# A change to a kernel

A Trainium2 kernel in raw Bass. Each change is traced through the code before it is run; then its result is given, and at the end why.

## The inputs

From the reference program:

~~~python
kernel_name = 'mk_flamingo_gated_d2_seqx_r8_cdb7c4'
~~~

The reference program's inputs, by name, type and shape:

~~~text
x: float32 [64, 128, 128]
ctx_1024: float32 [64, 120, 128]
mask_BxS2_if1: int32 [64, 120]
g_xattn: float32 [2]
g_ffn: float32 [2]
L0_xattn_ln_gamma: float32 [128]
L0_xattn_ln_beta: float32 [128]
L0_xattn_W_in: float32 [128, 1024]
L0_xattn_W_out: float32 [1024, 128]
L0_xattn_b_out: float32 [128]
L0_ffn_Wg_s: float32 [256, 128]
L0_ffn_Wu_s: float32 [256, 128]
L0_ffn_Wd_s: float32 [128, 256]
L0_ffn_Wg: float32 [8, 256, 128]
L0_ffn_Wu: float32 [8, 256, 128]
L0_ffn_Wd: float32 [8, 128, 256]
L0_ffn_Wr: float32 [8, 128]
L0_ffn_rb: float32 [8]
L1_xattn_Wq: float32 [128, 1024]
L1_xattn_bq: float32 [1024]
L1_xattn_Wk: float32 [128, 1024]
L1_xattn_bk: float32 [1024]
L1_xattn_Wv: float32 [128, 1024]
L1_xattn_bv: float32 [1024]
L1_xattn_Wo: float32 [1024, 128]
L1_xattn_bo: float32 [128]
L1_ffn_gate_w: float32 [8, 128]
L1_ffn_correction_bias: float32 [8]
L1_ffn_Wg: float32 [8, 128, 64]
L1_ffn_Wu: float32 [8, 128, 64]
L1_ffn_Wd: float32 [8, 64, 128]
L1_ffn_Wg_s: float32 [128, 64]
L1_ffn_Wu_s: float32 [128, 64]
L1_ffn_Wd_s: float32 [64, 128]
~~~

## The kernel

This version passes the check below. Parts that the changes do not touch are left out, as marked.

~~~python
from contextlib import ExitStack
import concourse.bass as bass
from concourse import mybir
F32 = mybir.dt.float32
F32R = mybir.dt.float32r
I32 = mybir.dt.int32
ALU = mybir.AluOpType
ACT = mybir.ActivationFunctionType
AX_X = mybir.AxisListType.X
B, S, D = 64, 128, 128
SC = 120
H, DH = 16, 64
# ... lines 13 to 15 left out
G = B // NB
T = NB * S
TC = NB * SC
E = 8
# ... lines 20 to 35 left out
L0B_LATE = 2
QM = 5
KT_EARLY = 5
XB = 256
REGION = B * S + XB
XN = B * S * 2 // XB + E
N_DUMP = 11
X_TRIP, X_RING = 12, 4
X_TRIPS = XN // X_TRIP
NT = XN + 5
DUMP = 100
ROWS = E * REGION + (DUMP + 2 - B * S * 2 // XB) * XB
A_JOBS = {"L0A": 2 + MT, "KT": 2 * NB, "F0": 3, "F0K": 3 + 2 * NB, "XF": 1, "X": 2 * X_TRIP, "QA": 2 + 2 * QM,
          "QB": 2 * (MT - QM), "L1": BLK + 2 * NB - D_HALVES, "R1": 1, "F1": U1}
D_JOBS = {"L0A": 2 * NB, "Q": 1, "L0B": BLK + 2 * NB, "F0": 2, "F0K": 2, "F0Y": 1, "X": 2 * X_TRIP, "XL": 1,
          "QA": QM - 2, "QB": 2 * NB - QM + 2 + EARLY, "L1": BLK - EARLY + D_HALVES, "F1": U1 + 2 * (U1 - 1) + 1}
M_JOBS = {"KT": 2, "L0B": 1, "F0": 1, "F0K": 3, "F0Y": 1, "L1": 1, "R1": 1}
LN1 = {"stat": NB, "aggr": NB, "rstd": 2}
RAISED = {
    "N": {"stat": 2 * NB, "aggr": 2 * NB, "rstd": 9, "xn0": 2 * NB, "x_in": 16, "c_in": 16},
    "L0A": {"vsq": NB, "kn2": NB, "qsq": MT, "nrm": 1, "hi": 2, "lo": 2},
    "KT": {"vs": NB, "nrm": 7, "logs": 2},
    "Q": {"scr": 16, "xb": 1},
    "L0B": LN1 | {"xn1": NB, "tanh": BLK, "zq_in": 16 * BLK // RING, "ab_in": 32 * NB},
    "F0": {"gate": 1},
# ... lines 61 to 67 stand in the diff
    "QB": {"rmax": 2 * EARLY},
    "L1": LN1 | {"xn3": NB, "rmax": 2 * (BLK - EARLY), "exp": BLK, "rsum": BLK, "pnorm": BLK},
    "R1": {"lo": 1, "gate1": 1, "route1": 20},
    "F1": {"out": 16, "added": 3 * 2 * (U1 - 1)},
}
RAISED["F0K"] = RAISED["F0"] | RAISED["KT"]
for _s in ("XF",):
    RAISED[_s] = {}
for _s in RAISED:
    RAISED[_s] = RAISED[_s] | {"a_full": A_JOBS.get(_s, 0), "a_done": A_JOBS.get(_s, 0),
                               "d_full": D_JOBS.get(_s, 0), "d_done": D_JOBS.get(_s, 0),
                               "m_full": M_JOBS.get(_s, 0), "m_done": M_JOBS.get(_s, 0)}
SECTIONS = [
    (1, [("N", 0), ("L0A", 0), ("KT", 0), ("Q", 0)]),
    (G - 1, [("N", 1), ("L0B", 0), ("L0A", 1), ("F0K", 0), ("Q", 1), ("F0Y", 0), ("W", 0)]),
    (1, [("L0B", G - 1), ("F0", G - 1), ("F0Y", G - 1), ("W", G - 1), ("RT", 0), ("XF", 0)]),
    (X_TRIPS, [("X", 0)]),
    (1, [("XL", 0), ("G", 0), ("QA", 0), ("QB", 0)]),
    (G - 1, [("G", 1), ("L1", 0), ("QA", 1), ("R1", 0), ("QB", 1), ("F1", 0)]),
    (1, [("L1", G - 1), ("R1", G - 1), ("F1", G - 1)]),
]
OPEN, ATTN0, ROUTED, EXPERTS, TURN, ATTN1, CLOSE = range(len(SECTIONS))
def raised(stages, sem):
    return sum(RAISED[s].get(sem, 0) for s, _ in stages)
for _trips, _stages in SECTIONS:
# ... lines 93 to 112 left out
    def __call__(self, sem, k=0):
        n = self.so_far(sem) + k
        each = raised(self.stages, sem)
        return self.t * each + n if self.trips > 1 and each else n
def run_stages(eng, programs):
    for section, (trips, stages) in enumerate(SECTIONS):
        if trips == 1:
            for n, (stage, d) in enumerate(stages):
                programs.get(stage, nothing)(d, At(section, n, 0))
        else:
            with eng.Fori(0, trips) as t:
                for n, (stage, d) in enumerate(stages):
                    programs.get(stage, nothing)(t + d, At(section, n, t))
# ... lines 126 to 131 left out
def kt_job(at, j):
    if at.stage() == "KT":
        return j
    return 1 + j if j < KT_EARLY else 3 + j
def g0_job(at, half):
    return (1 + KT_EARLY if at.stage() == "F0K" else 1) + half
# ... lines 138 to 157 left out
def flamingo_kernel(nc, x, ctx_in, mask, g_xattn, g_ffn, ln_gamma, ln_beta, w_in, w_out, b_out,
                    w0g, w0u, w0d, w0r, r0b, wq, bq, wk, bk, wv, bv, wo, bo,
                    w1r, c1b, w1g, w1u, w1d, w1gs, w1us, w1ds, out, scratch):
    with ExitStack() as ctx:
        def sb(name, shape, dt=F32):
            return ctx.enter_context(nc.sbuf_tensor(name, shape, dt))
        def sem(name):
            return ctx.enter_context(nc.semaphore(name))
# ... lines 166 to 193 left out
        before = sb("before", [128, E, E])
# ... lines 195 to 197 left out
        zeros = sb("zeros", [128, D])
        passed = sb("passed", [128, 4])
# ... lines 200 to 219 left out
        xn = {k: sb(f"xn_{k}", [128, NB, D]) for k in ("L0A", "F0", "L1")}
# ... lines 221 to 250 left out
        xs_in = sb("xs_in", [128, X_RING, 2, D])
        ws = sb("ws", [128, X_RING, 3, I0])
        xsT = sb("xsT", [128, 2, XB])
        ys_sb = sb("ys_sb", [128, X_RING, 2, D])
        hid_x = pT_hid[:].rearrange("p (r h t) -> p r h t", r=4, h=2)
        table = sb("table", [128, 2, NT], I32)
        ends = sb("ends", [128, E], I32)
# ... lines 258 to 295 left out
        n_blocks = sb("n_blocks", [128, E])
        blocks_before = sb("blocks_before", [128, E + 1])
        shift = sb("shift", [128, E + 1])
        expert_of = sb("expert_of", [128, NT])
        row_of = sb("row_of", [128, NT])
        cw1 = sb("cw1", [128, NB, E])
        PA = ctx.enter_context(nc.psum_tensor("PA", [128, A_BANKS, 512], F32))
        PD = ctx.enter_context(nc.psum_tensor("PD", [128, D_BANKS, 512], F32))
        PM = ctx.enter_context(nc.psum_tensor("PM", [128, 512], F32))
        w_proj = sem("w_proj")
        w_attn0 = sem("w_attn0")
        w_small = sem("w_small")
        w_ffn0 = sem("w_ffn0")
        w_attn1 = sem("w_attn1")
        w_ffn1 = sem("w_ffn1")
        const = sem("const")
        w_hi, w_lo = sem("w_hi"), sem("w_lo")
        hi_ready, lo_ready = sem("hi_ready"), sem("lo_ready")
        gated = sem("gated")
        scaled = sem("scaled")
        bvb = sem("bvb")
        bias1_full = sem("bias1_full")
        a_full, a_done = sem("a_full"), sem("a_done")
        d_full, d_done = sem("d_full"), sem("d_done")
        m_full, m_done = sem("m_full"), sem("m_done")
# ... lines 321 to 327 stand in the diff
        ys_stored = [sem(f"ys_stored{i}") for i in range(X_RING)]
        ys_last = sem("ys_last")
        g_loaded, y_loaded, comb, back_ready = sem("g_loaded"), sem("y_loaded"), sem("comb"), sem("back_ready")
        stat, aggr, rstd = sem("stat"), sem("aggr"), sem("rstd")
        xn0_ready, xn1_ready, xn2_ready, xn3_ready = sem("xn0_ready"), sem("xn1_ready"), sem("xn2_ready"), sem("xn3_ready")
        vsq_ready, kn2_ready = sem("vsq_ready"), sem("kn2_ready")
        qsq_ready = sem("qsq_ready")
        nrm, logs, scr_written = sem("nrm"), sem("logs"), sem("scr_written")
        zq_loaded = [sem(f"zq_loaded{i}") for i in range(RING)]
        ab_loaded = [sem(f"ab_loaded{i}") for i in range(2)]
        vs_ready, tanh_ready = sem("vs_ready"), sem("tanh_ready")
        xb_ready = sem("xb_ready")
        mask_ready = sem("mask_ready")
        rmax, exp_ready, rsum, pnorm = sem("rmax"), sem("exp_ready"), sem("rsum"), sem("pnorm")
        route, gate_ready, route1, gate1_ready = sem("route"), sem("gate_ready"), sem("route1"), sem("gate1_ready")
        added = sem("added")
        out_written = sem("out_written")
        x_g = x.rearrange("(g b) s d -> g s b d", b=NB)
        c_g = ctx_in.rearrange("(g b) s d -> g s b d", b=NB)
        out_g = out.rearrange("(g b) s d -> g s b d", b=NB)
        mask_g = mask.rearrange("(g b) s -> g (b s)", b=NB)
        xs = nc.dram_tensor("xs", (ROWS, D), F32, kind="Internal").ap()
        w0_all = nc.dram_tensor("w0_all", (E + 1, 128, 3, I0), F32, kind="Internal").ap()
        ys = nc.dram_tensor("ys", ((XN + 2) * XB, D), F32, kind="Internal").ap()
        x2_kept = nc.dram_tensor("x2_kept", (G, 128, NB, D), F32, kind="Internal").ap()
        pos_kept = nc.dram_tensor("pos_kept", (G, 128, 2 * NB), F32, kind="Internal").ap()
        sc_kept = nc.dram_tensor("sc_kept", (G, 128, 2, NB), F32, kind="Internal").ap()
# ... lines 355 to 372 left out
        def _(sp):
# ... lines 374 to 398 left out
            def s_q(g, at):
# ... lines 400 to 406 left out
                if at.section == OPEN:
                    for part, src in enumerate((w0g, w0u, w0d.rearrange("p u h d -> p u (h d)"))):
                        sp.dma_start(w0_all[:, :, part, :].rearrange("e p n -> p e n"), src).then_inc(w0_joined, 16)
# ... lines 410 to 417 left out
            zero_rows = zeros[:].unsqueeze(1).broadcast_to([128, 2, D])
# ... lines 419 to 438 left out
            def s_rt(g, at):
                sp.wait_ge(table_ready, at("table", 17))
                sp.wait_ge(moved, 1 + G)
                for e in range(E):
                    end = sp.value_load(ends[0:1, e:e + 1], min_val=0, max_val=ROWS - XB)
                    sp.dma_start(xs[bass.ds(end, XB), :].rearrange("(r p) d -> p r d", r=2), zero_rows).then_inc(padded, 16)
                sp.wait_ge(padded, 16 * (E + N_DUMP))
            def load_rows(entry, k):
                row = sp.value_load(table[0:1, 0, entry], min_val=0, max_val=ROWS - XB)
                sp.dma_start(xs_in[:, k % X_RING, :, :], xs[bass.ds(row, XB), :].rearrange("(r p) d -> p r d", r=2)
                             ).then_inc(xs_loaded[k % X_RING], 16)
            def store_rows(entry, k, done):
                sp.dma_start(ys_b[entry].rearrange("r p d -> p r d"), ys_sb[:, k % X_RING, :, :]).then_inc(done, 16)
            ys_b = ys.rearrange("(n r p) d -> n r p d", r=2, p=128)
            def s_xf(g, at):
                for k in range(3):
                    load_rows(slice(k + 2, k + 3), k)
            def s_x(g, at):
                for j in range(X_TRIP):
                    k = at.t * X_TRIP + j
                    sp.wait_ge(a_full, at("a_full", 2 * j - 2))
                    load_rows(bass.ds(k + 5, 1), j + 3)
                    sp.wait_ge(d_done, at("d_done", 2 * j))
                    store_rows(k, j - 2, ys_stored[(j - 2) % X_RING])
            def s_xl(g, at):
                sp.wait_ge(d_done, at("d_done", 1))
                for k in (XN - 2, XN - 1):
                    store_rows(k + 2, k, ys_last)
# ... lines 467 to 472 stand in the diff
                    sp.wait_ge(comb, at("comb"))
                    sp.wait_ge(mask_ready, at("mask"))
                    sp.wait_ge(a_done, at("a_done"))
                sp.dma_start(posg[:], pos_kept[g]).then_inc(g_loaded, 16)
                sp.dma_start(scg[:], sc_kept[g]).then_inc(g_loaded, 16)
                sp.dma_start(xg[:], x2_kept[g]).then_inc(g_loaded, 16)
                sp.dma_start(c_raw[:], c_g[g]).then_inc(craw_loaded, 16)
                sp.dma_start(mask_in[:], mask_g[g].rearrange("(a n) -> a n", a=1).broadcast_to([128, TC])).then_inc(mask_loaded, 16)
            def s_f1(g, at):
                sp.wait_ge(d_done, at("d_done", D_JOBS["F1"]))
                sp.dma_start(out_g[g], x3[:]).then_inc(out_written, 16)
            run_stages(sp, {"N": s_n, "L0A": s_l0a, "Q": s_q, "L0B": s_l0b, "W": s_w, "RT": s_rt, "XF": s_xf, "X": s_x,
                            "XL": s_xl, "G": s_g, "F1": s_f1})
            sp.wait_ge(out_written, 16 * G + 16)
            sp.wait_ge(scr_written, 16 * G)
        @block.gpsimd
        def _(pool):
            for tile, value in ((ident, 0.0), (causal, 0.0), (head_of, 0.0), (before, 1.0), (before4, 1.0),
                                (eps4, LN_EPS), (minus_half, -0.5), (w1d_sb, 0.0), (n2, 1.0)):
                pool.memset(tile[:], value).then_inc(const, 1)
            pool.memset(x3[:], 0.0).then_inc(out_written, 16)
            pool.wait_ge(const, 9)
            pool.affine_select(out=ident[:], in_=ident[:], compare_op=ALU.not_equal, fill=1.0, base=0,
                               pattern=[[-1, 128]], channel_multiplier=1).then_inc(const, 1)
            pool.affine_select(out=causal[:], in_=causal[:], compare_op=ALU.is_ge, fill=MASKED, base=0,
                               pattern=[[-1, SC]], channel_multiplier=1).then_inc(const, 1)
            pool.wait_ge(const, 11)
            by_head = head_of[:].rearrange("p g c -> p (g c)")
            pool.memset(by_head[0:64, 0::32 + 2], 1.0).then_inc(const, 1)
            pool.wait_ge(const, 12)
            pool.memset(by_head[64:128, 1::32 + 2], 1.0).then_inc(const, 1)
            pool.wait_ge(const, 13)
            pool.affine_select(out=before[:], in_=before[:], compare_op=ALU.is_ge, fill=0.0, base=-1,
                               pattern=[[1, E], [-1, E]], channel_multiplier=0).then_inc(const, 1)
            pool.affine_select(out=before4[:], in_=before4[:], compare_op=ALU.is_ge, fill=0.0, base=-1,
                               pattern=[[1, E // 2], [-1, E // 2]], channel_multiplier=0).then_inc(const, 1)
            pool.memset(earlier[:], 1.0).then_inc(const, 1)
            pool.memset(ones[:], 1.0).then_inc(const, 1)
            pool.memset(zeros[:], 0.0).then_inc(const, 1)
            pool.memset(below[:], 1.0).then_inc(const, 1)
            for e in range(E + 1):
                pool.memset(first_row[:, e:e + 1], float(e * REGION)).then_inc(const, 1)
            pool.memset(ys_sb[:], 0.0).then_inc(const, 1)
            pool.memset(ws[:, X_RING - 1, 2, :], 0.0).then_inc(const, 1)
# ... lines 517 to 524 stand in the diff
            pool.affine_select(out=below[:], in_=below[:], compare_op=ALU.is_ge, fill=0.0, base=-1,
                               pattern=[[1, E + 1], [-1, E]], channel_multiplier=0).then_inc(const, 1)
            pool.iota(expert_no[:], pattern=[[1, E + 1]], base=0, channel_multiplier=0,
                      allow_small_or_imprecise_dtypes=True).then_inc(const, 1)
            pool.iota(ramp[:], pattern=[[XB, B * S // XB]], base=0, channel_multiplier=0,
                      allow_small_or_imprecise_dtypes=True).then_inc(const, 1)
            pool.iota(block_no[:], pattern=[[1, NT]], base=-2, channel_multiplier=0,
                      allow_small_or_imprecise_dtypes=True).then_inc(const, 1)
            pool.wait_ge(const, N_CONST - 2)
            for k in range(2):
                pool.memset(block_no[:, k:k + 1], float(DUMP + k)).then_inc(const, 1)
            def rstd_of(at, k, n, src, dst, parts=128):
                pool.tensor_tensor(rst[0:parts, dst, :], src, eps4[0:parts, :], ALU.add).then_inc(rstd, 1)
                pool.wait_ge(rstd, at("rstd", k + 1))
                pool.tensor_tensor(rst[0:parts, dst, :], rst[0:parts, dst, :], minus_half[0:parts, :], ALU.pow).then_inc(rstd, 1)
            def p_n(g, at):
                if at.section == OPEN:
                    input_norms(at)
            def input_norms(at):
                pool.wait_ge(aggr, at("aggr", NB))
                rstd_of(at, 0, 2, mv[:, 0:NB, 1], 0)
                pool.wait_ge(rstd, at("rstd", 2))
                pool.tensor_tensor(rst[:, 1, :], rst[:, 0, :], rst[:, 0, :], ALU.mult).then_inc(rstd, 1)
                pool.wait_ge(rstd, at("rstd", 3))
                pool.tensor_tensor(rst[:, 1, :], rst[:, 1, :], mv[:, 0:NB, 1], ALU.mult).then_inc(rstd, 1)
# ... lines 550 to 558 left out
            def p_l0a(g, at):
# ... lines 560 to 562 left out
            def scale_values(at):
                pool.wait_ge(nrm, at("nrm", 7))
                for b in range(NB):
                    pool.wait_ge(a_full, at("a_full", kt_job(at, 2 * b + 1) + 1))
                    val = v_sb[:, b, :].rearrange("p (h d) -> p h d", h=H)
                    pool.tensor_tensor(val, val, rkh[:, b * H:(b + 1) * H].unsqueeze(2).broadcast_to([SC, H, DH]),
                                       ALU.mult).then_inc(vs_ready, 1)
            def p_kt(g, at):
                scale_values(at)
            def p_q(g, at):
                if at.section == ATTN0:
                    pool.wait_ge(d_done, at.coming("F0Y")("d_done", 1))
                pool.wait_ge(scaled, 2)
                pool.wait_ge(x_loaded, at("x_in"))
                pool.tensor_tensor(x1[:], x_in[:], bias0_sb[:].unsqueeze(1).broadcast_to([128, NB, D]), ALU.add).then_inc(xb_ready, 1)
            def p_l0b(g, at):
                if at.section == ATTN0:
                    input_norms(at.before())
                p_ln(at, 5)
            def p_w(g, at):
                pool.wait_ge(place, at("place"))
                pool.tensor_tensor(passed[:, 0:1], zeros[:, 0:1], zeros[:, 0:1], ALU.add)
                for k in range(2):
                    for b in range(NB):
                        pool.indirect_dma_start(xs, bass.IndirectOffsetOnAxis(pos[:, k * NB + b:k * NB + b + 1], 0),
# ... lines 588 to 608 stand in the diff
                pool.tensor_tensor(passed[:, 1:2], zeros[:, 0:1], zeros[:, 0:1], ALU.add)
                for k in range(2):
                    for b in range(NB):
                        pool.indirect_dma_start(yg[:, k, b, :], None, ys,
                                                bass.IndirectOffsetOnAxis(pos_y[:, k * NB + b:k * NB + b + 1], 0)).then_inc(y_loaded, 16)
            def combine(at):
                pool.wait_ge(y_loaded, at("y_in", 16 * 2 * NB))
                pool.wait_ge(g_loaded, at("g_in", 48))
                if at.section == ATTN1:
                    pool.wait_ge(xn2_ready, at("xn2"))
                for k in range(2):
                    pool.tensor_tensor(yg[:, k, :, :], yg[:, k, :, :], scg[:, k, :].unsqueeze(2).broadcast_to([128, NB, D]),
                                       ALU.mult).then_inc(comb, 1)
                pool.wait_ge(comb, at("comb", 1))
                pool.tensor_tensor(xc[:], xg[:], yg[:, 0, :, :], ALU.add).then_inc(comb, 1)
                pool.wait_ge(comb, at("comb", 3))
                pool.tensor_tensor(xc[:], xc[:], yg[:, 1, :, :], ALU.add).then_inc(comb, 1)
            def p_g(g, at):
                if at.section == TURN:
                    pool.wait_ge(ys_last, 32)
                    for k in range(X_RING):
                        pool.wait_ge(ys_stored[k], 16 + 16 * XN // X_RING)
                if at.section == TURN:
                    gather(at)
                    combine(at)
                    p_ln(at, 7)
            def p_qa(g, at):
                pool.wait_ge(scaled, 7)
                pool.wait_ge(m_done, at("m_done"))
                pool.wait_ge(comb, at("comb"))
                pool.tensor_tensor(x2[:], xc[:], bias1_sb[:].unsqueeze(1).broadcast_to([128, NB, D]), ALU.add).then_inc(xb_ready, 1)
            def p_l1(g, at):
                for n in range(BLK):
                    blk = er[:, n % RING, 0:HB * SC].rearrange("p (h k) -> p h k", h=HB)
                    pool.wait_ge(rsum, at("rsum", n + 1))
                    pool.tensor_tensor(blk, blk, rrc[:, n % RING, :].unsqueeze(2).broadcast_to([128, HB, SC]),
                                       ALU.mult).then_inc(pnorm, 1)
                    if n == 1 and at.section == ATTN1:
                        gather(at.before())
                    if n == 6 and at.section == ATTN1:
                        combine(at.before())
                    if n == 13 and at.section == ATTN1:
                        p_ln(at.before(), 7)
# ... lines 652 to 658 stand in the diff
            act.wait_ge(w_small, N_SMALL)
            nc.scalar.activation(gates[:], gates_in[:], ACT.Tanh).then_inc(gated, 1)
            act.wait_ge(w_proj, 16 * (4 + 2 * 2))
            for hi, lo, whole in PARTS:
                nc.scalar.activation(hi, whole, ACT.Copy).then_inc(w_hi, 1)
            def bank(at, k):
                act.wait_ge(a_full, at("a_full", k + 1))
                return PA[:, at.bank("a_done", A_BANKS, k), :]
            def inputs(at, k, **norm):
                width, hi, whole = ((T, xT[:], x_all), (TC, cT.rearrange("p b k -> p (b k)"), c_all))[k]
                src = bank(at, k)[:, 0:width]
                func = ACT.Identity if norm else ACT.Copy
                nc.scalar.activation(hi, src, func, **norm).then_inc(hi_ready, 1)
                nc.scalar.activation(whole, src, func, **norm).then_inc(a_done, 1)
            def a_l0a(g, at):
                if at.after("L0B"):
                    act.wait_ge(d_done, at.before()("d_done", s_job(BLK - RING + 1) + 1))
                for k in range(2):
                    inputs(at, k, bias=beta_sb[:, 0:1], scale=gamma_sb[:, 0:1])
                def square(b):
                    act.wait_ge(d_done, at("d_done", 2 * b + 2))
                    if b >= 1:
                        act.wait_ge(kn2_ready, at("kn2", b))
                    nc.scalar.activation(vsq[:], v_sb[:, b, :], ACT.Square).then_inc(vsq_ready, 1)
# ... lines 683 to 733 left out
                            row = er[:, n % RING, i * SC:(i + 1) * SC]
                            last = nc.scalar.activation(row, row, ACT.Exp, bias=nmx[:, n % RING, i:i + 1], scale=DH ** -0.5,
                                                        accum_out=rsm[:, n % RING, i:i + 1])
                        last.then_inc(exp_ready, 1)
                    if T_LAG <= s < BLK + T_LAG:
                        n = s - T_LAG
                        nc.scalar.activation(pT[:, n % P_RING, :, :], bank(at, t_job(n))[0:SC, :].rearrange(
                            "p (h q) -> p h q", h=HB), ACT.Copy).then_inc(a_done, 1)
                    if s >= AV_LAG + 2 * D_HALVES and (s - AV_LAG) % 2 == 0:
                        k = (s - AV_LAG) // 2
                        nc.scalar.activation(oT[:, k % 2, :, :], bank(at, ot_job(k)).rearrange("p (m q) -> p m q", m=NB),
                                             ACT.Copy).then_inc(a_done, 1)
            def a_f0(g, at):
                with_kt = at.stage() == "F0K"
                nc.scalar.activation(xTf, bank(at, 0), ACT.Copy).then_inc(a_done, 1)
                if with_kt:
                    for j in range(KT_EARLY - 1):
                        keys(at, kt_job(at, j), j)
                    log_norms(at)
                    keys(at, kt_job(at, KT_EARLY - 1), KT_EARLY - 1)
                for half in range(2):
                    nc.scalar.activation(sg[:, half, :], bank(at, g0_job(at, half)), ACT.Silu).then_inc(a_done, 1)
                act.wait_ge(m_done, at("m_done", M_JOBS[at.stage()]))
                nc.scalar.activation(gth[:], lgt[:], ACT.Tanh, scale=0.5).then_inc(gate_ready, 1)
# ... lines 758 to 767 stand in the diff
            def a_r1(g, at):
                nc.scalar.activation(cx_hi, bank(at, 0), ACT.Copy)
                nc.scalar.activation(xTf1, bank(at, 0), ACT.Copy).then_inc(a_done, 1)
            def a_f1(g, at):
                if at.after("R1"):
                    gate1(at.before())
                for j in range(U1):
                    if j >= 2:
                        act.wait_ge(d_done, at("d_done", u1_job(j - 2) + 1))
                    parts = 64 if j == 0 else 128
                    nc.scalar.activation(sg[0:parts, j % 2, :], bank(at, j)[0:parts, :], ACT.Silu).then_inc(a_done, 1)
            run_stages(act, {"L0A": a_l0a, "KT": a_kt, "F0K": a_f0, "L0B": a_l0b, "F0": a_f0, "XF": a_xf, "X": a_x, "QA": a_qa,
                             "QB": a_qb, "L1": a_l1, "R1": a_r1, "F1": a_f1})
        @block.vector
        def _(dve):
            for k, (hi, lo, whole) in enumerate(PARTS):
                dve.wait_ge(w_hi, k + 1)
                nc.vector.tensor_tensor(lo, whole, hi.bitcast(F32), ALU.subtract).then_inc(w_lo, 1)
            dve.wait_ge(const, N_CONST)
            dve.wait_ge(gated, 1)
            dve.wait_ge(w_attn0, 16)
            nc.vector.tensor_scalar(wout_sb[:], wout_sb[:], gates[:, 0:1], 0.5, ALU.mult, ALU.mult).then_inc(scaled, 1)
            nc.vector.tensor_scalar(bias0_sb[:], bias0_sb[:], gates[:, 0:1], None, ALU.mult).then_inc(scaled, 1)
            nc.vector.tensor_scalar(bias1_sb[:], bias1_sb[:], gates[:, 1:2], None, ALU.mult).then_inc(scaled, 1)
# ... lines 792 to 794 left out
            def scale_rest():
# ... lines 796 to 803 left out
                nc.vector.tensor_tensor(bias1_sb[:], PM[:, 0:D], bias1_sb[:], ALU.add).then_inc(scaled, 1)
            def bank(at, k):
                dve.wait_ge(d_full, at("d_full", k + 1))
# ... lines 807 to 818 left out
            def input_norms(at, step):
# ... lines 820 to 825 left out
                if step == 2:
                    dve.wait_ge(rstd, at("rstd", 7))
                    normalise(x_in, xn["L0A"], 0, 3, 128, xn0_ready)
# ... lines 829 to 841 left out
            def v_l0a(g, at):
                if at.section == OPEN:
                    lower_parts(at)
                def key_norms(b):
                    dve.wait_ge(vsq_ready, at("vsq", b + 1))
                    nc.vector.tensor_reduce(nw[0:SC, 1, b * H:(b + 1) * H],
                                            vsq[:].rearrange("p (h d) -> p h d", h=H), AX_X, ALU.add).then_inc(kn2_ready, 1)
                for j in range(2 * NB):
# ... lines 850 to 853 left out
                    if j == 1 and at.after("L0B"):
                        dve.wait_ge(moved, at("moved", 1))
# ... lines 856 to 868 left out
            def norm_roots(at):
# ... lines 870 to 876 left out
                nc.vector.scalar_tensor_tensor(qrow[:, 1, :], nw2[:, 0, :], 1.5, rn0[:, 0, :], ALU.add, ALU.mult).then_inc(nrm, 1)
                nc.vector.scalar_tensor_tensor(rkh[:], nw2[0:SC, 1, :], 1.5, rn0[0:SC, 1, :], ALU.add, ALU.mult).then_inc(nrm, 1)
                nc.vector.tensor_scalar(zk[:], lg2[0:SC, 1, :], 0.25, -HALF_LOG_COS_EPS, ALU.mult, ALU.add).then_inc(nrm, 1)
# ... lines 880 to 883 left out
            def residual(at, src, dst):
                dve.wait_ge(xb_ready, at("xb"))
                dve.wait_ge(m_full, at("m_full", 1))
                nc.vector.tensor_tensor(dst[:], PM[:].rearrange("p (b d) -> p b d", b=NB), src[:], ALU.add).then_inc(m_done, 1)
# ... lines 888 to 891 left out
            def v_l0b(g, at):
                dve.wait_ge(scaled, 3)
                for s in range(BLK + 4):
                    if s < BLK:
                        dve.wait_ge(tanh_ready, at("tanh", s + 1))
                        nc.vector.scalar_tensor_tensor(pT[:, s % P_RING, :, :].rearrange("p h q -> p (h q)"),
                                                       er[0:SC, s % RING, :], 1.0, bank(at, s_job(s))[0:SC, :],
                                                       ALU.add, ALU.mult).then_inc(d_done, 1)
# ... lines 900 to 906 left out
                if at.section == ATTN0:
                    lower_parts(at.coming("L0A"))
                residual(at, x1, x1)
                row_stats(at, 0, x1, 2 * NB, 128)
            def v_qa(g, at):
# ... lines 912 to 916 left out
                nc.vector.tensor_tensor(maskb, maskb, causal[:].unsqueeze(1).broadcast_to([128, NB, SC]),
                                        ALU.add).then_inc(mask_ready, 1)
# ... lines 919 to 934 left out
            def masked_scores(at, n):
# ... lines 936 to 939 left out
                nc.vector.tensor_tensor(blk, bank(at, s1_job(n))[:, 0:HB * SC].rearrange("p (h k) -> p h k", h=HB),
                                        maskb[:, n * HB // H, :].unsqueeze(1).broadcast_to([128, HB, SC]),
                                        ALU.add).then_inc(d_done, 1)
# ... lines 943 to 970 left out
            def places(at):
                dve.wait_ge(table_ready, 17)
# ... lines 973 to 979 left out
                nc.vector.tensor_reduce(back[:], above[:], AX_X, ALU.add).then_inc(back_ready, 1)
# ... lines 981 to 990 left out
            def ranks(done, name, at, k, scores, tri, n, beats, ties):
# ... lines 992 to 1001 left out
                nc.vector.tensor_reduce(rank[:, :, 0:n], beats, AX_X, ALU.add).then_inc(done, 1)
# ... lines 1003 to 1006 left out
            def router0(at):
                dve.wait_ge(gate_ready, at("gate"))
                nc.vector.tensor_scalar(prob[:], gth[:], 0.5, 0.5, ALU.mult, ALU.add).then_inc(route, 1)
# ... lines 1010 to 1012 left out
            def router1(at):
                dve.wait_ge(gate1_ready, at("gate1", 1))
                nc.vector.tensor_scalar(prob1[:], gth1[:], 0.5, 0.5, ALU.mult, ALU.add).then_inc(route1, 1)
                dve.wait_ge(route1, at("route1", 1))
                nc.vector.tensor_tensor(biased[:], prob1[:], c1b_sb[:].unsqueeze(1).broadcast_to([128, NB, E]),
                                        ALU.add).then_inc(route1, 1)
                dve.wait_ge(route1, at("route1", 2))
                nc.vector.tensor_tensor(gsum[:], pairs[:, :, :, 0], pairs[:, :, :, 1], ALU.add).then_inc(route1, 1)
# ... lines 1021 to 1028 left out
            def router1_experts(at):
# ... lines 1030 to 1032 left out
                nc.vector.tensor_reduce(wsum[:], wsel[:], AX_X, ALU.add).then_inc(route1, 1)
                dve.wait_ge(route1, at("route1", 17))
                nc.vector.tensor_scalar(wrec[:], wsum[:], 1e-20, 1 / ROUTE_SCALE, ALU.add, ALU.mult).then_inc(route1, 1)
# ... lines 1036 to 1041 left out
            def v_f0(g, at):
                with_kt = at.stage() == "F0K"
                if at.after("L0B"):
                    dve.wait_ge(moved, at("moved", 1))
# ... lines 1046 to 1049 left out
                nc.vector.tensor_tensor(lgt[:], PM[:, 0:NB * E].rearrange("p (b e) -> p b e", b=NB),
                                        r0b_sb[:].unsqueeze(1).broadcast_to([128, NB, E]), ALU.add).then_inc(m_done, 1)
# ... lines 1052 to 1058 left out
            def v_f0y(g, at):
                router0(at)
                dve.wait_ge(kept, at("kept", 16))
                nc.vector.tensor_tensor(x2[:], bank(at, 0).rearrange("p (b d) -> p b d", b=NB), x1[:], ALU.add).then_inc(d_done, 1)
                dve.wait_ge(m_full, at("m_full", 1))
                nc.vector.tensor_tensor(spot[:], PM[:, 0:NB * E].rearrange("p (b e) -> p b e", b=NB),
                                        start_row[:].unsqueeze(1).broadcast_to([128, NB, E]), ALU.add).then_inc(place, 1)
                dve.wait_ge(place, at("place", 1))
                nc.vector.tensor_tensor(start_row[:], start_row[:], PM[:, NB * E:NB * E + E], ALU.add).then_inc(m_done, 1)
# ... lines 1068 to 1073 left out
                nc.vector.tensor_reduce(picked[:].rearrange("p k b -> p (k b)"), pick[:].rearrange("p k b e -> p (k b) e"),
                                        AX_X, ALU.add).then_inc(place, 1)
# ... lines 1076 to 1080 left out
            def v_rt(g, at):
                n = at("table")
                nc.vector.tensor_tensor(count[:], start_row[:], first_row[:, 0:E], ALU.subtract).then_inc(table_ready, 1)
                dve.wait_ge(table_ready, n + 1)
                full = room[:, 0:E * (B * S // XB)].rearrange("p (e n) -> p e n", e=E)
                nc.vector.tensor_tensor(full, count[:].unsqueeze(2).broadcast_to([128, E, B * S // XB]),
                                        ramp[:].unsqueeze(1).broadcast_to([128, E, B * S // XB]), ALU.is_gt).then_inc(table_ready, 1)
                dve.wait_ge(table_ready, n + 2)
                nc.vector.tensor_reduce(n_blocks[:], full, AX_X, ALU.add).then_inc(table_ready, 1)
                dve.wait_ge(table_ready, n + 3)
                lower = room[:, 512:512 + (E + 1) * E].rearrange("p (i j) -> p i j", i=E + 1)
                nc.vector.tensor_tensor(lower, below[:], n_blocks[:].unsqueeze(1).broadcast_to([128, E + 1, E]), ALU.mult).then_inc(table_ready, 1)
                dve.wait_ge(table_ready, n + 4)
                nc.vector.tensor_reduce(blocks_before[:], lower, AX_X, ALU.add).then_inc(table_ready, 1)
                dve.wait_ge(table_ready, n + 5)
                nc.vector.scalar_tensor_tensor(shift[:], blocks_before[:], float(-XB), first_row[:], ALU.mult, ALU.add).then_inc(table_ready, 1)
                past = room[:, 0:NT * E].rearrange("p (n e) -> p n e", n=NT)
                nc.vector.tensor_tensor(past, block_no[:].unsqueeze(2).broadcast_to([128, NT, E]),
                                        blocks_before[:, 1:E + 1].unsqueeze(1).broadcast_to([128, NT, E]), ALU.is_ge).then_inc(table_ready, 1)
                dve.wait_ge(table_ready, n + 7)
                nc.vector.tensor_reduce(expert_of[:], past, AX_X, ALU.add).then_inc(table_ready, 1)
                dve.wait_ge(table_ready, n + 8)
                mine = room[:, 1024:1024 + NT * (E + 1)].rearrange("p (n e) -> p n e", n=NT)
                nc.vector.tensor_tensor(mine, expert_of[:].unsqueeze(2).broadcast_to([128, NT, E + 1]),
                                        expert_no[:].unsqueeze(1).broadcast_to([128, NT, E + 1]), ALU.is_equal).then_inc(table_ready, 1)
                dve.wait_ge(table_ready, n + 9)
                nc.vector.tensor_tensor(mine, mine, shift[:].unsqueeze(1).broadcast_to([128, NT, E + 1]), ALU.mult).then_inc(table_ready, 1)
                dve.wait_ge(table_ready, n + 10)
                nc.vector.tensor_reduce(row_of[:], mine, AX_X, ALU.add).then_inc(table_ready, 1)
                dve.wait_ge(table_ready, n + 11)
                nc.vector.scalar_tensor_tensor(row_of[:], block_no[:], float(XB), row_of[:], ALU.mult, ALU.add).then_inc(table_ready, 1)
                dve.wait_ge(table_ready, n + 12)
                nc.vector.tensor_copy(table[:, 0, :], row_of[:]).then_inc(table_ready, 1)
                nc.vector.tensor_copy(table[:, 1, :], expert_of[:]).then_inc(table_ready, 1)
                nc.vector.tensor_copy(ends[:], start_row[:]).then_inc(table_ready, 1)
                nc.vector.tensor_tensor(step_of[:, 1:E], shift[:, 1:E], shift[:, 0:E - 1], ALU.subtract).then_inc(table_ready, 1)
                nc.vector.tensor_scalar(step_of[:, 0:1], shift[:, 0:1], float(-2 * XB), None, ALU.add).then_inc(table_ready, 1)
                scale_rest()
            def v_x(g, at):
                for j in range(X_TRIP):
# ... lines 1121 to 1123 left out
                    k = (j - 1) % X_RING
                    dve.wait_ge(ys_stored[k], at("ys_out", 16 + 16 * ((j - 1) // X_RING + (k >= 2))))
                    nc.vector.tensor_copy(ys_sb[:, k, :, :], bank(at, 2 * j + 1)[:, 0:2 * D].rearrange("p (r d) -> p r d", r=2)).then_inc(d_done, 1)
            def v_xl(g, at):
                k = (XN - 1) % X_RING
                dve.wait_ge(ys_stored[k], at("ys_out", 16))
# ... lines 1130 to 1135 left out
            def v_f1(g, at):
                for u in range(U1 + 1):
# ... lines 1138 to 1142 left out
                    if u == 1:
# ... lines 1144 to 1148 left out
                        nc.vector.tensor_tensor(x3[:], y, x3[:], ALU.add).then_inc(d_done, 1)
                    if u >= 2:
                        for part in range(2):
                            dve.wait_ge(d_done, at("d_done", y1_job(u - 2, part if u > 2 else 0) + 1))
                            y = bank(at, y1_job(u - 1, part)).rearrange("p (b e d) -> p b e d", b=2, e=2)
                            for r in range(2):
                                e = 2 * (u - 2) + r
                                for b in range(2):
                                    tile = x3[:, 2 * part + b, :]
                                    step = nc.vector.scalar_tensor_tensor(tile, y[:, b, r, :], cw1[:, 2 * part + b, e:e + 1],
                                                                          tile, ALU.mult, ALU.add)
# ... lines 1160 to 1164 left out
            run_stages(dve, {"N": v_n, "L0A": v_l0a, "KT": v_kt, "Q": v_q, "L0B": v_l0b, "F0": v_f0, "F0K": v_f0, "F0Y": v_f0y,
                             "RT": v_rt, "X": v_x, "XL": v_xl, "G": v_g, "QA": v_qa, "QB": v_qb, "L1": v_l1, "R1": v_r1, "F1": v_f1})
        @block.tensor
        def _(pe):
# ... lines 1169 to 1207 left out
            def values(at, job, weights, j):
                b, half = j // 2, j % 2
                cols = slice(half * 512, half * 512 + 512)
                product(d_bank(at, job)[0:SC, :], (cT[:, b, :], cT_lo[:, b, :]),
                        (weights[0][:, cols], weights[1][:, cols])).then_inc(d_full, 1)
            def t_l0a(g, at):
# ... lines 1214 to 1217 left out
                turn_tiles(at, 0, xn["L0A"], 128, S)
                pe.wait_ge(xn0_ready, at("xn0"))
                turn_tiles(at, 1, c_in, SC, SC)
                if at.after("L0B"):
                    finish_l0b(at.before())
                for m in range(MT):
                    rows = slice(m * 128, (m + 1) * 128)
# ... lines 1225 to 1247 left out
            def t_q(g, at):
                pe.wait_ge(nrm, at("nrm", -2))
                pe.transpose(d_bank(at, 0)[:, 0:128], qrow[:].rearrange("p a b -> p (a b)"), ident[:]).then_inc(d_full, 1)
# ... lines 1251 to 1274 left out
            def key_scores(k, even, odd):
                b = k // 2
                for i in range(HB):
                    t = HB * (k % 2) + i
                    cols = slice(i * S, (i + 1) * S)
                    up = pe.matmul(even[0:SC, cols], kT[0:64, b, t, :], qT[0:64, t, b * S:(b + 1) * S], start=True, stop=True)
                    low = pe.matmul(odd[0:SC, cols], kT[64:128, b, t, :], qT[64:128, t, b * S:(b + 1) * S], start=True, stop=True)
                up.then_inc(d_full, 1)
                low.then_inc(d_full, 1)
            def query_scores(k, even, odd):
                b = k // 2
                for i in range(HB):
                    t = HB * (k % 2) + i
                    cols = slice(i * SC, (i + 1) * SC)
                    up = pe.matmul(even[:, cols], qT[0:64, t, b * S:(b + 1) * S], kT[0:64, b, t, :], start=True, stop=True)
                    low = pe.matmul(odd[:, cols], qT[64:128, t, b * S:(b + 1) * S], kT[64:128, b, t, :], start=True, stop=True)
                up.then_inc(d_full, 1)
                low.then_inc(d_full, 1)
            def t_l0b(g, at):
                pe.wait_ge(scaled, 3)
                for s in range(BLK + 4):
# ... lines 1296 to 1305 left out
                    if s >= 3 and s % 2 == 1 and (s - 3) // 2 < 2 * NB:
# ... lines 1307 to 1309 left out
                        attention_out(dst, k).then_inc(d_full, 1)
# ... lines 1311 to 1332 left out
            def project_in(at, tiles):
                for m in tiles:
                    rows = slice(m * 128, (m + 1) * 128)
# ... lines 1336 to 1352 left out
            def t_l1(g, at):
                for s in range(EARLY, BLK + AV_LAG + 2):
# ... lines 1355 to 1374 left out
                    if s >= AV_LAG and s % 2 == 0 and (s - AV_LAG) // 2 < 2 * NB:
                        k = (s - AV_LAG) // 2
                        if k < D_HALVES:
                            dst = d_bank(at, ov_job(k))
                            pe.wait_ge(a_done, at("a_done", t_job(2 * k + 1) + 1))
                            attention_out(dst, k).then_inc(d_full, 1)
# ... lines 1381 to 1389 left out
            def t_f0(g, at):
                pe.wait_ge(scaled, 4)
                pe.wait_ge(xn1_ready, at("xn1"))
                with_kt = at.stage() == "F0K"
# ... lines 1394 to 1405 left out
                for half in range(2):
                    cols = slice(half * 128, half * 128 + 128)
                    pe.matmul(a_bank(at, g0_job(at, half)), w0g_sb[:, cols], xTf, start=True, stop=True).then_inc(a_full, 1)
                    pe.matmul(d_bank(at, half), w0u_sb[:, cols], xTf, start=True, stop=True).then_inc(d_full, 1)
# ... lines 1410 to 1412 left out
            def t_f0y(g, at):
# ... lines 1414 to 1419 left out
                last.then_inc(d_full, 1)
# ... lines 1421 to 1431 left out
            def turn_rows(at, job, k):
                dst = a_bank(at, job)
                for r in range(2):
                    last = pe.transpose(dst[:, r * 128:(r + 1) * 128], xs_in[:, k % X_RING, r, :], ident[:])
                last.then_inc(a_full, 1)
            def expert_out(at, job, k):
                dst = d_bank(at, job, job - (2 if at.stage() == "X" else 1))
                for r in range(2):
                    for half in range(2):
                        last = pe.matmul(dst[:, r * D:(r + 1) * D], hid_x[:, k % 4, half, r * 128:(r + 1) * 128],
                                         ws[:, k % X_RING, 2, half * D:(half + 1) * D], start=(half == 0), stop=(half == 1))
                last.then_inc(d_full, 1)
# ... lines 1444 to 1446 left out
            def t_x(g, at):
                for j in range(X_TRIP):
                    pe.wait_ge(ws_loaded[j % X_RING], at("ws_in", 16 * (j // X_RING + 1)))
                    gate, up = a_bank(at, 2 * j, 2 * j), d_bank(at, 2 * j)
                    for part, dst, full in ((0, gate, a_full), (1, up, d_full)):
                        for half in range(2):
                            last = pe.matmul(dst[:, half * XB:(half + 1) * XB], ws[:, j % X_RING, part, half * 128:half * 128 + 128],
                                             xsT[:, j % 2, :], start=True, stop=True)
                        last.then_inc(full, 1)
                    pe.wait_ge(xs_loaded[(j + 1) % X_RING], at("xs_in", 16 * ((j + 1) // X_RING + 1)))
                    turn_rows(at, 2 * j + 1, j + 1)
                    expert_out(at, 2 * j + 1, j - 1)
            def t_xl(g, at):
                expert_out(at, 0, XN - 1)
# ... lines 1461 to 1466 left out
            def t_f1(g, at):
                for u in range(U1 + 1):
                    if u < U1:
# ... lines 1470 to 1474 left out
                        product(d_bank(at, u1_job(u))[0:rows, :], (w1u_hi[:, w, 0:rows], w1u_lo[:, w, 0:rows]),
                                (cx_hi, cx_lo)).then_inc(d_full, 1)
                    if u == 1:
# ... lines 1478 to 1481 left out
                        last.then_inc(d_full, 1)
                    if u >= 2:
                        for part in range(2):
# ... lines 1485 to 1489 left out
                            last.then_inc(d_full, 1)
            run_stages(pe, {"L0A": t_l0a, "KT": t_kt, "F0K": t_f0, "Q": t_q, "L0B": t_l0b, "F0": t_f0, "F0Y": t_f0y, "RT": t_rt, "XF": t_xf,
                            "X": t_x, "XL": t_xl, "QA": t_qa, "QB": t_qb, "L1": t_l1, "R1": t_r1, "F1": t_f1})
def kernel(**inputs):
# ... lines 1494 to 1524 left out
    scratch = nc.dram_tensor("scratch", (G, 128, 128), F32, kind="Internal").ap()
# ... lines 1526 to 1528 left out
~~~

## The check

Each version is built for the chip and then run in the instruction-level simulator with its race detector on. The run must end, and the outputs must be finite and agree with the reference within bounds. A version can fail by a data race, a semaphore race, a deadlock, NaN or inf, wrong values, a read of memory that it has not written, or a refusal by the build. The simulator fills memory that was never written with NaN and refuses most reads of bytes that still belong to an earlier tile. The race detector takes semaphore waits and drains, with what follows from them, as order. Queue order serves between TensorE's matmuls and transposes, except in the row-tile case below; on another engine it does not order a compute instruction's write after an earlier compute instruction's read, whatever the distance. It also counts as data races, when nothing orders them, two engines on one PSUM bank and 32-partition quadrant, reads included; two matmuls from different row tiles of one tiling mode into one bank and quadrant; and two Pool instructions in which different Q7 cores both read or both write the same 16 partitions, the cores being counted from each operand's start partition. A wait on an engine's compute instruction covers its earlier compute instructions. Most reads of SBUF or PSUM bytes last written under another tensor's name are refused, padding included.

## Change 1, to the kernel above

~~~diff
--- before.py
+++ after.py
@@ -61,7 +61,7 @@
     "F0Y": {"route": 7, "place": 9},
     "W": {"moved": 1, "kept": 48, "sent": 16 * 2 * NB},
     "RT": {"table": 17},
-    "X": {"asked": X_TRIP, "xs_in": 16 * X_TRIP // X_RING, "ws_in": 16 * X_TRIP // X_RING, "ys_out": 16 * X_TRIP // X_RING},
+    "X": {"xs_in": 16 * X_TRIP // X_RING, "ws_in": 16 * X_TRIP // X_RING, "ys_out": 16 * X_TRIP // X_RING},
     "XL": {"ys_all": 32},
     "G": LN1 | {"back": 4, "g_in": 48, "y_in": 16 * 2 * NB, "comb": 4, "xn2": NB, "craw_in": 16, "mask_in": 16},
     "QA": {"hi": 2, "lo": 2, "mask": 2, "xb": 1},
@@ -321,7 +321,6 @@
         x_loaded, c_loaded = sem("x_loaded"), sem("c_loaded")
         craw_loaded, mask_loaded = sem("craw_loaded"), sem("mask_loaded")
         place, kept, sent, moved, w0_joined = sem("place"), sem("kept"), sem("sent"), sem("moved"), sem("w0_joined")
-        asked = sem("asked")
         table_ready, padded = sem("table_ready"), sem("padded")
         xs_loaded = [sem(f"xs_loaded{i}") for i in range(X_RING)]
         ws_loaded = [sem(f"ws_loaded{i}") for i in range(X_RING)]
@@ -467,6 +466,8 @@
                 sp.wait_ge(ys_last, 32)
                 for k in range(X_RING):
                     sp.wait_ge(ys_stored[k], 16 + 16 * XN // X_RING)
+                for k in range(2):
+                    sp.wait_ge(ws_loaded[k], 16 + 16 * XN // X_RING)
             def s_g(g, at):
                 sp.wait_ge(kept, 16 + 48 * G)
                 if at.section == ATTN1:
@@ -517,8 +518,7 @@
             for k in range(X_RING):
                 pool.memset(posg[:, k:k + 1], 0.0).then_inc(ys_stored[k], 16)
             pool.memset(scg[:], 0.0).then_inc(kept, 16)
-            pool.memset(passed[:, 0:3], 0.0).then_inc(moved, 1)
-            pool.memset(passed[:, 3:4], 0.0).then_inc(asked, 1)
+            pool.memset(passed[:], 0.0).then_inc(moved, 1)
             pool.wait_ge(const, 30)
             pool.affine_select(out=earlier[:], in_=earlier[:], compare_op=ALU.is_ge, fill=0.0, base=-1,
                                pattern=[[1, 128]], channel_multiplier=-1).then_inc(const, 1)
@@ -588,21 +588,6 @@
                                                 xn["F0"][:, b, :], None).then_inc(sent, 16)
                 pool.wait_ge(sent, at("sent", 16 * 2 * NB))
                 pool.tensor_tensor(passed[:, 2:3], zeros[:, 0:1], zeros[:, 0:1], ALU.add).then_inc(moved, 1)
-            def load_expert(entry, k):
-                e = pool.value_load(table[0:1, 1, entry], min_val=0, max_val=E)
-                pool.dma_start(ws[:, k % X_RING, :, :], w0_all[bass.ds(e, 1), :, :, :].rearrange("e p w n -> (e p) w n")
-                               ).then_inc(ws_loaded[k % X_RING], 16)
-            def p_xf(g, at):
-                pool.wait_ge(table_ready, at("table"))
-                pool.wait_ge(w0_joined, 48)
-                for k in range(2):
-                    load_expert(slice(k + 2, k + 3), k)
-            def p_x(g, at):
-                for j in range(X_TRIP):
-                    pool.wait_ge(d_full, at("d_full", 2 * j))
-                    pool.wait_ge(asked, at("asked", j + 1))
-                    pool.tensor_tensor(passed[:, 3:4], zeros[:, 0:1], zeros[:, 0:1], ALU.add).then_inc(asked, 1)
-                    load_expert(bass.ds(at.t * X_TRIP + j + 4, 1), j + 2)
             def gather(at):
                 pool.wait_ge(comb, at("comb"))
                 pool.wait_ge(back_ready, at("back", 4))
@@ -652,7 +637,7 @@
                 p_ln(at, 6)
             def p_f0(g, at):
                 scale_values(at)
-            run_stages(pool, {"N": p_n, "L0A": p_l0a, "KT": p_kt, "F0K": p_f0, "Q": p_q, "L0B": p_l0b, "W": p_w, "XF": p_xf, "X": p_x, "G": p_g,
+            run_stages(pool, {"N": p_n, "L0A": p_l0a, "KT": p_kt, "F0K": p_f0, "Q": p_q, "L0B": p_l0b, "W": p_w, "G": p_g,
                               "QA": p_qa, "L1": p_l1})
         @block.scalar
         def _(act):
@@ -758,10 +743,20 @@
                 if with_kt:
                     for j in range(KT_EARLY, 2 * NB):
                         keys(at, kt_job(at, j), j)
+            def load_expert(entry, k):
+                e = act.value_load(table[0:1, 1, entry], min_val=0, max_val=E)
+                act.dma_start(ws[:, k % X_RING, :, :], w0_all[bass.ds(e, 1), :, :, :].rearrange("e p w n -> (e p) w n")
+                              ).then_inc(ws_loaded[k % X_RING], 16)
             def a_xf(g, at):
+                act.wait_ge(table_ready, at("table"))
+                act.wait_ge(w0_joined, 48)
+                for k in range(2):
+                    load_expert(slice(k + 2, k + 3), k)
                 nc.scalar.activation(xsT[:, 0, :], bank(at, 0)[:, 0:XB], ACT.Copy).then_inc(a_done, 1)
             def a_x(g, at):
                 for j in range(X_TRIP):
+                    act.wait_ge(d_full, at("d_full", 2 * j))
+                    load_expert(bass.ds(at.t * X_TRIP + j + 4, 1), j + 2)
                     act.wait_ge(d_done, at("d_done", 2 * (j - 2) + 1))
                     nc.scalar.activation(sg[:, j % 2, :], bank(at, 2 * j), ACT.Silu).then_inc(a_done, 1)
                     nc.scalar.activation(xsT[:, (j + 1) % 2, :], bank(at, 2 * j + 1)[:, 0:XB], ACT.Copy).then_inc(a_done, 1)
~~~

### Trace

**Step 1. Hunks in order.**
- RAISED["X"]: the key "asked" goes. "xs_in", "ws_in" and "ys_out" stay.
- Semaphore `asked` is no longer allocated.
- `s_xl` (SP): new waits on `ws_loaded[0]` and `ws_loaded[1]` for 16 + 16*XN//X_RING.
- Pool setup: one memset of `passed[:]` raises `moved`. The memset of column 3 that raised `asked` goes.
- Pool: `load_expert`, `p_xf` and `p_x` are removed, with their waits on `table_ready`, `w0_joined`, `d_full` and `asked`.
- Pool `run_stages`: "XF" and "X" leave the map.
- ACT: `load_expert` is added. `a_xf` gets two waits and loads 0 and 1. `a_x` gets a `d_full` wait and one load per block, into `ws` from `w0_all`.

**Step 2. Constants.** XN = 64*128*2/256 + 8 = 72, X_TRIPS = 6, NT = 77. Loads per slot in one trip: j+2 for j = 0..11 is 2..13, three per slot, 48 per trip. This agrees with "ws_in": 48.

**Step 3. Can the SP waits be reached?** Slots 0 and 1 get 16 each in XF plus 6*48 = 288 in X, so 304. The wait asks 16 + 16*72/4 = 304, which is the exact total. Slots 2 and 3 end at 288 and are not in `range(2)`. Their last loads (blocks 70 and 71) are waited for by PE with `ws_loaded[j % X_RING]` at j = 10 and 11 of trip 5. The last two loads, blocks 72 and 73, have no consumer, and the new waits collect them.

**Step 4. Index ranges.** Entry is t*12 + j + 4, at most 60 + 15 = 75, inside 77. Block b uses entry b+2: in XF `slice(k + 2, k + 3)`, in X block j+2 uses j+4. Both agree, and they equal the removed Pool entries.

**Step 5. Is `table` readable by ACT?** DVE writes `table` among its 17 `table_ready` increments. `act.wait_ge(table_ready, at("table"))` in XF follows RT in the same section, so it asks 17. Later trips' `value_load` calls come after that wait on ACT, and nothing printed writes `table` afterwards. `w0_all` is written by three SP DMAs raising `w0_joined` to 48, and ACT waits for the full 48.

**Step 6. Is a slot overwritten while PE reads it?** In iteration j PE raises `d_full` twice: after the up projection (job 2j) and after `expert_out(at, 2 * j + 1, j - 1)`. ACT's wait asks for 2j counts, so the `expert_out` of iteration j-1 has ended.
- That one reads block j-2, slot (j-2)%4, which is (j+2)%4, the load's target.
- j = 0, t = 0: slot 2 has had no reader.
- j = 1, t = 0: count 2 covers `expert_out` with k = -1, which reads slot 3 part 2. The load goes to slot 3.
- j = 5: count 10 covers block 3, slot 3. The load of block 7 goes to slot 3.
- j = 0, t = 1: the base is 24 counts higher, covering block 10, slot 2. The load of block 14 goes to slot 2.
- j = 11, t = 5: count 22 covers block 69, slot 1. The load of block 73 goes to slot 1.

The gate and up reads of the same block are earlier on TensorE, whose matmuls complete in program order. No overwrite while reading.

**Step 7. What about Pool's memset of `ws[:, X_RING - 1, 2, :]` against the ACT DMA?** Formerly both came from Pool. Now DVE runs `dve.wait_ge(const, N_CONST)` before any `table_ready` increment, and ACT waits for `table_ready`. The memset raises `const`, so it is ordered before every load from ACT.

**Step 8. Two DMAs in flight on one semaphore?** The Trainium skill (DMA: Bandwidth & Descriptors) warns that two in-flight DMAs sharing a semaphore can let a wait pass early. The load of block b+4 is issued only after `expert_out` of block b, which follows PE's wait on that slot's earlier 16. Each slot thus has one DMA in flight at a time. PE's thresholds: slot 0 at j = 0 asks 16 (XF), j = 4 asks 32 (X load at j = 2), j = 8 asks 48 (j = 6). Slot 3 at j = 11 asks 48 (loads at j = 1, 5, 9).

**Step 9. Does the new ACT wait form a cycle?** Before `Silu` of block j, ACT waits for `expert_out` of block j-2.
- That needs `hid_x` of j-2, which DVE makes from `Silu` of j-2. ACT did that two iterations earlier.
- PE also needs `turn_rows(at, 2 * j - 1, j)` of iteration j-1. Its rows come from SP's load at iteration j-3, which waits for a_full 2(j-3)-2, an older count.
- PE's banks need older ACT and DVE jobs. The bodies of `a_bank` and `d_bank` are left out, but the third argument job-2 points to DVE's job 2j-4, fed by `Silu` of j-2.
- DVE's ys copy waits for SP stores, which wait for `d_done` of 2j, an old count as well.

Nothing PE must do in iteration j-1 needs ACT's iteration j. At j = 0 the awaited jobs belong to the previous trip, whose ACT work is complete by then. Overlap shrinks, but progress remains.

**Step 10. Can XF stall?** `table_ready` reaches 17 before `scale_rest()` in `v_rt`, and its inputs come from F0Y, for which ACT has finished its part. `w0_joined` comes from SP in OPEN. No cycle here.

**Step 11. Is the DMA legal from ACT?** Source and destination are both F32 (`ws` takes the default of `sb`), so there is no cast. The Trainium skill (same page) ties casting and accumulating to SWDGE and allows plain copies from SP or ACT. SP already uses `value_load` with `bass.ds` for a DRAM address. The shape is 128 x 3 x I0 on both sides, as before. Register pressure on ACT cannot be computed from the printed part. Twelve loads per body match SP's pattern.

**Step 12. Which Pool waits disappeared, and does later Pool code need them?** Pool now reaches `p_g` early. It waits there for `ys_last` 32 and each `ys_stored[k]` at 304. `ys_last` rises only after SP's `d_done` wait in XL, hence after all of DVE's X jobs. `gather` also waits for `back_ready`. Pool touches nothing between W and those waits, so the removed waits protected only the moved loads and the removed write of `passed[:, 3:4]`.

**Step 13. `passed` and `moved`.** `moved` still gets one initial increment, matching `moved, 1 + G`. Columns 0, 1 and 2 are rewritten after Pool's later wait for `const` at N_CONST - 2, which covers the earlier memset. Column 3 has no user now. `const` counts are untouched, so the wait for 30 and N_CONST hold. No printed line still names `asked`.

**Step 14. Weighing.** No fault was found. The riskiest new access is the ACT DMA into `ws[:, (j+2) % 4]`, closed by `act.wait_ge(d_full, at("d_full", 2 * j))`. The residual risk lies in left-out bank helpers and ACT registers. The forecast is that the changed version passes.

Verdict before the run: it passes the check (chance of passing: 88 in 100).

### Result

The version passed the check. It also gave the right result on a Trainium2 chip.

## Why change 1 passed

A near version failed with a semaphore race:

~~~text
SemaphoreRace: The program ends on core 0 but no engine of the core is ordered after these semaphore increments. Wait for each on core 0 before the program ends (a plain Pool drain also waits for Pool's own DMAs):
  semaphore $136 ws_loaded0: Activation (I-2354) (incremented it to 304)
  semaphore $137 ws_loaded1: Activation (I-2388) (incremented it to 304)
~~~

From that version to this one:

~~~diff
--- before.py
+++ after.py
@@ -467,4 +467,6 @@
                 for k in range(X_RING):
                     sp.wait_ge(ys_stored[k], 16 + 16 * XN // X_RING)
+                for k in range(2):
+                    sp.wait_ge(ws_loaded[k], 16 + 16 * XN // X_RING)
             def s_g(g, at):
                 sp.wait_ge(kept, 16 + 48 * G)
~~~

The easiest place to break was the end of the program. The moved loads run two blocks past the last one computed: iterations 10 and 11 of trip 5 load blocks 72 and 73 into slots 0 and 1, and no matmul uses them. TensorE's last waits on `ws_loaded[0]` and `ws_loaded[1]` ask 5*48 + 48 = 288, while each reaches 16 + 6*48 = 304. In `s_xl`, `sp.wait_ge(ws_loaded[k], 16 + 16 * XN // X_RING)` asks exactly 304 for both.

The near version lacks only those two lines. Its message names `ws_loaded0` and `ws_loaded1`, "incremented it to 304" by Activation I-2354 and I-2388. The rule comes from the message: some engine must be ordered after every DMA's increment before the program ends. It adds that a plain Pool drain also waits for Pool's own DMAs, which likely covered the two spare loads while Pool issued them. Slots 2 and 3 end at 288, which TensorE awaits.

Inside the loop, `act.wait_ge(d_full, at("d_full", 2 * j))` holds each load until `expert_out` of block j-2, the slot's last reader, has ended. `act.wait_ge(table_ready, at("table"))` and `act.wait_ge(w0_joined, 48)` order ACT after the table and the joined weights.

The trace in hindsight. The forecast was right. Step 3 decided it: 304 on slots 0 and 1, 288 on slots 2 and 3, and two loads without a consumer. It did not state the end-of-program rule, and step 14 ranked the slot reuse as the greater risk; the near run failed on the end wait.

Step 9 is false for trip 0: "At j = 0 the awaited jobs belong to the previous trip". There the wait counts `d_full` jobs of earlier sections, since XF has no D job. The conclusion stands.

Steps 9 and 11 rested on the left-out bank helpers and an unknown register count; the pass settles both for this build, and the correct chip result supports it.

To carry over. When prefetching DMAs move from Pool to ACT, recount each ring semaphore's final value against its last consumer wait, and check that some engine waits for the loads that no consumer uses.
